# First version of the full adaLN block (SSM and GRU recurrence, top-1 mixture of experts) as one raw five-engine software pipeline with hand-placed semaphores

A Trainium2 kernel in raw Bass, reviewed for correctness before it was run.

## The reference

~~~python
import numpy as np
import jax
import jax.numpy as jnp
def _softmax(x, axis=-1):
    return jax.nn.softmax(x, axis=axis)
def _gelu(x):
    return jax.nn.gelu(x, approximate=True)
def _silu(x):
    return jax.nn.silu(x)
def _sigmoid(x):
    return jax.nn.sigmoid(x)
def _layernorm(x, axis=-1, eps=1e-05):
    m = jnp.mean(x, axis=axis, keepdims=True)
    v = jnp.var(x, axis=axis, keepdims=True)
    return (x - m) / jnp.sqrt(v + eps)
def _scatter_add(tgt, idx, src, axis=0):
    return tgt.at[idx].add(src)
def _segment_sum(src, seg, n):
    return jax.ops.segment_sum(src, seg, n)
kernel_name = 'mk_adaln_d1_jaxref_r8_7c14a1'
def setup_inputs(seed: int=0):
    np.random.seed(seed)
    _w = jnp.asarray
    def _L0_attn_setup():
        import jax, jax.numpy as jnp
        import numpy as np
        DIM, SSM, RNN = (128, 64, 128)
        key = jax.random.key(seed)
        ks = jax.random.split(key, 16)
        s = 0.02
        B, N = (8, 256)
        return {'x': jax.random.normal(ks[0], (B, N, DIM), jnp.float32), 'A': jax.random.normal(ks[1], (SSM, SSM), jnp.float32) * s, 'Bw': jax.random.normal(ks[2], (SSM, DIM), jnp.float32) * s, 'Bb': jnp.zeros((SSM,), jnp.float32), 'Cw': jax.random.normal(ks[3], (DIM, SSM), jnp.float32) * s, 'Cb': jnp.zeros((DIM,), jnp.float32), 'Dw': jax.random.normal(ks[4], (DIM, DIM), jnp.float32) * s, 'Db': jnp.zeros((DIM,), jnp.float32), 'W_ih': jax.random.normal(ks[5], (3 * RNN, DIM), jnp.float32) * s, 'b_ih': jnp.zeros((3 * RNN,), jnp.float32), 'W_hh': jax.random.normal(ks[6], (3 * RNN, RNN), jnp.float32) * s, 'b_hh': jnp.zeros((3 * RNN,), jnp.float32), 'proj_w': jax.random.normal(ks[7], (DIM, RNN), jnp.float32) * s, 'proj_b': jnp.zeros((DIM,), jnp.float32), 'gate_w': jax.random.normal(ks[8], (2, DIM), jnp.float32) * s, 'gate_b': jnp.zeros((2,), jnp.float32)}
    _L0_attn_in = _L0_attn_setup()
    def _L0_ffn_setup():
        import jax, jax.numpy as jnp
        import numpy as np
        B, S, H, E, DFF = (4, 512, 128, 8, 512)
        key = jax.random.key(seed)
        k0, k1, k2, k3 = jax.random.split(key, 4)
        hidden_states = jax.random.normal(k0, (B, S, H), dtype=jnp.float32)
        gate_w = jax.random.normal(k1, (E, H), dtype=jnp.float32) * 0.02
        w1 = jax.random.normal(k2, (E, H, DFF), dtype=jnp.float32) * 0.02
        b1 = jnp.zeros((E, DFF), dtype=jnp.float32)
        w2 = jax.random.normal(k3, (E, DFF, H), dtype=jnp.float32) * 0.02
        b2 = jnp.zeros((E, H), dtype=jnp.float32)
        return {'hidden_states': hidden_states, 'gate_w': gate_w, 'w1': w1, 'b1': b1, 'w2': w2, 'b2': b2}
    _L0_ffn_in = _L0_ffn_setup()
    _L0_c = _w((lambda *s: np.random.randn(*s).astype(np.float32) * 0.05)(8, 128))
    _L0_wmod = _w((lambda *s: np.random.randn(*s).astype(np.float32) * 0.05)(128, 6 * 128) * 128 ** (-0.5))
    _d = {'L0_attn_x': _L0_attn_in['x'], 'L0_attn_A': _L0_attn_in['A'], 'L0_attn_Bw': _L0_attn_in['Bw'], 'L0_attn_Bb': _L0_attn_in['Bb'], 'L0_attn_Cw': _L0_attn_in['Cw'], 'L0_attn_Cb': _L0_attn_in['Cb'], 'L0_attn_Dw': _L0_attn_in['Dw'], 'L0_attn_Db': _L0_attn_in['Db'], 'L0_attn_W_ih': _L0_attn_in['W_ih'], 'L0_attn_b_ih': _L0_attn_in['b_ih'], 'L0_attn_W_hh': _L0_attn_in['W_hh'], 'L0_attn_b_hh': _L0_attn_in['b_hh'], 'L0_attn_proj_w': _L0_attn_in['proj_w'], 'L0_attn_proj_b': _L0_attn_in['proj_b'], 'L0_attn_gate_w': _L0_attn_in['gate_w'], 'L0_attn_gate_b': _L0_attn_in['gate_b'], 'L0_ffn_gate_w': _L0_ffn_in['gate_w'], 'L0_ffn_w1': _L0_ffn_in['w1'], 'L0_ffn_b1': _L0_ffn_in['b1'], 'L0_ffn_w2': _L0_ffn_in['w2'], 'L0_ffn_b2': _L0_ffn_in['b2'], 'L0_c': _L0_c, 'L0_wmod': _L0_wmod}
    _x0 = _d['L0_attn_x']
    _d['L0_attn_x'] = jax.random.normal(jax.random.fold_in(jax.random.key(seed), 1), (8, 512, 128), dtype=_x0.dtype)
    del _x0
    return _d
def reference(L0_attn_x, L0_attn_A, L0_attn_Bw, L0_attn_Bb, L0_attn_Cw, L0_attn_Cb, L0_attn_Dw, L0_attn_Db, L0_attn_W_ih, L0_attn_b_ih, L0_attn_W_hh, L0_attn_b_hh, L0_attn_proj_w, L0_attn_proj_b, L0_attn_gate_w, L0_attn_gate_b, L0_ffn_gate_w, L0_ffn_w1, L0_ffn_b1, L0_ffn_w2, L0_ffn_b2, L0_c, L0_wmod):
    def _L0_attn_ref(x, A, Bw, Bb, Cw, Cb, Dw, Db, W_ih, b_ih, W_hh, b_hh, proj_w, proj_b, gate_w, gate_b):
        import jax, jax.numpy as jnp
        import numpy as np
        DIM, SSM, RNN = (128, 64, 128)
        B, N, D = x.shape
        R = W_hh.shape[1]
        bx = jnp.einsum('bnd,sd->bns', x, Bw) + Bb
        dx = jnp.einsum('bnd,ed->bne', x, Dw) + Db
        gx = jax.nn.sigmoid(jnp.einsum('bnd,gd->bng', x, gate_w) + gate_b)
        ih = jnp.einsum('bnd,rd->bnr', x, W_ih) + b_ih
        bx_t = jnp.swapaxes(bx, 0, 1)
        dx_t = jnp.swapaxes(dx, 0, 1)
        gx_t = jnp.swapaxes(gx, 0, 1)
        ih_t = jnp.swapaxes(ih, 0, 1)
        h_ssm0 = jnp.zeros((B, A.shape[0]), x.dtype)
        h_rnn0 = jnp.zeros((B, R), x.dtype)
        def step(carry, inp):
            h_ssm, h_rnn = carry
            bxt, dxt, gxt, iht = inp
            h_ssm = jax.nn.silu(h_ssm @ A.T + bxt)
            y_ssm = h_ssm @ Cw.T + Cb + dxt
            hh = h_rnn @ W_hh.T + b_hh
            i_r, i_z, i_n = jnp.split(iht, 3, axis=-1)
            h_r, h_z, h_n = jnp.split(hh, 3, axis=-1)
            r = jax.nn.sigmoid(i_r + h_r)
            z = jax.nn.sigmoid(i_z + h_z)
            n = jnp.tanh(i_n + r * h_n)
            h_rnn = (1.0 - z) * n + z * h_rnn
            y_rnn = h_rnn @ proj_w.T + proj_b
            fused = gxt[:, :1] * y_ssm + gxt[:, 1:2] * y_rnn
            return ((h_ssm, h_rnn), fused)
        _, out = jax.lax.scan(step, (h_ssm0, h_rnn0), (bx_t, dx_t, gx_t, ih_t))
        return jnp.swapaxes(out, 0, 1)
    def _L0_ffn_ref(hidden_states, gate_w, w1, b1, w2, b2):
        import jax, jax.numpy as jnp
        import numpy as np
        B, S, H, E, DFF = (4, 512, 128, 8, 512)
        b, s, h = hidden_states.shape
        x = hidden_states.reshape(-1, h)
        gate_logits = x @ gate_w.T
        gate_probs = jax.nn.softmax(gate_logits, axis=-1)
        expert_idx = jnp.argmax(gate_probs, axis=-1)
        expert_w = jnp.take_along_axis(gate_probs, expert_idx[:, None], axis=1)[:, 0]
        out = jnp.zeros_like(x)
        n_experts = w1.shape[0]
        for e in range(n_experts):
            ye = jax.nn.relu(x @ w1[e] + b1[e]) @ w2[e] + b2[e]
            sel = (expert_idx == e)[:, None]
            out = out + jnp.where(sel, ye * expert_w[:, None], 0.0)
        return out.reshape(b, s, h)
    x = L0_attn_x
    mod = (_silu(L0_c) @ L0_wmod).reshape(L0_c.shape[0], 6, 1, -1)
    sa, ca, ga, sb, cb, gb = (mod[:, 0], mod[:, 1], mod[:, 2], mod[:, 3], mod[:, 4], mod[:, 5])
    ga = (2 * (ga >= 0) - 1) * jnp.maximum(jnp.abs(ga), 0.25)
    gb = (2 * (gb >= 0) - 1) * jnp.maximum(jnp.abs(gb), 0.25)
    h = _layernorm(x, axis=-1) * (1 + ca) + sa
    x = x + ga * _L0_attn_ref(h, L0_attn_A, L0_attn_Bw, L0_attn_Bb, L0_attn_Cw, L0_attn_Cb, L0_attn_Dw, L0_attn_Db, L0_attn_W_ih, L0_attn_b_ih, L0_attn_W_hh, L0_attn_b_hh, L0_attn_proj_w, L0_attn_proj_b, L0_attn_gate_w, L0_attn_gate_b)
    h = _layernorm(x, axis=-1) * (1 + cb) + sb
    x = x + gb * _L0_ffn_ref(h, L0_ffn_gate_w, L0_ffn_w1, L0_ffn_b1, L0_ffn_w2, L0_ffn_b2)
    return x
_drawn_inputs = setup_inputs
def setup_inputs(seed=0):
    import zlib
    import numpy as np
    out = dict(_drawn_inputs(seed))
    spreads = {'L0_attn_Bb': (0.0, 0.8),
     'L0_attn_Cb': (0.0, 0.571),
     'L0_attn_Db': (0.0, 0.614),
     'L0_attn_b_ih': (0.0, 0.8),
     'L0_attn_b_hh': (0.0, 0.8),
     'L0_attn_proj_b': (0.0, 0.582),
     'L0_attn_gate_b': (0.0, 0.8),
     'L0_ffn_b1': (0.0, 0.8),
     'L0_ffn_b2': (0.0, 0.8)}
    factors = {'L0_attn_A': 8.0,
     'L0_attn_Bw': 8.0,
     'L0_attn_Cw': 8.0,
     'L0_attn_W_ih': 8.0,
     'L0_attn_W_hh': 8.0,
     'L0_attn_proj_w': 8.0,
     'L0_attn_gate_w': 8.0,
     'L0_ffn_gate_w': 8.0,
     'L0_ffn_w1': 8.0,
     'L0_ffn_w2': 8.0}
    for name, (base, spread) in spreads.items():
        noise = np.random.default_rng([zlib.crc32(name.encode()), seed]).standard_normal(out[name].shape)
        drawn = base * np.exp(spread * noise) if base else spread * noise
        out[name] = jnp.asarray(drawn.astype(out[name].dtype))
    for name, factor in factors.items():
        out[name] = (out[name] * factor).astype(out[name].dtype)
    return out
~~~

## The kernel

A first version; none has passed the check yet.

The kernel processes 32 tiles of 16 time steps by 8 batches and overlaps three stages in each slot: layer norm and input projections of tile c+1, the recurrence of tile c, and the fusion, routing and expert layers of tiles c-1 and c-2. Expert work is cut into 16 small steps that fill the gaps of the serial recurrence. Biases enter PSUM through a nine-row matmul whose operands are an exact three-way bf16 split. The steady state is a 13-turn loop of two slots on every engine, and counting semaphores order each buffer.

~~~python
import concourse.bass as bass
from concourse import mybir
from contextlib import ExitStack
F32 = mybir.dt.float32
BF16 = mybir.dt.bfloat16
ALU = mybir.AluOpType
ACT = mybir.ActivationFunctionType
AX = mybir.AxisListType
P = 128
B = 8
T = 16
NT = 32
SSM = 64
E = 8
FC = 4
EPS = 1e-5
STEP_COLS = 3 * B
KB = 9
W_HH, W_IH, W_B, W_DG = 0, 3 * P, 6 * P, 7 * P
W_PROJ = W_DG + P + 2
W_ROUTE = W_PROJ + P
W_MOD = W_ROUTE + E
W_ALL = W_MOD + 6 * P
BI_GATE, BI_OUT = 0, P
BI_B2 = BI_OUT + 2 * P + 2
BI_ALL = BI_B2 + E * P
C_ID, C_SCORE = 0, P
C_ALL = C_SCORE + E
K_IND, K_ONES, K_MASK = 0, T * STEP_COLS, T * STEP_COLS + P
K_ALL = K_MASK + 3
Y_S, Y_G, Y_R = 0, P, P + 2
FFN0 = 12
LOOP_FIRST, LOOP_TURNS = 4, 13
def adaln_kernel(nc, x, silu_in, weights, ssm_weights, w1, b1, w2, col_bias, bias_a, bias_b,
                 bias_const, const, out):
    ctx = ExitStack()
    with ctx:
        def sb(name, shape, dt=F32):
            return ctx.enter_context(nc.sbuf_tensor(name, shape, dt))
        def bank(name):
            return ctx.enter_context(nc.psum_tensor(name, [P, 512], F32))
        def sem(name):
            return ctx.enter_context(nc.semaphore(name))
        x_sb = sb("x_sb", [P, NT * P])
        w_sb = sb("w_sb", [P, W_ALL])
        ws_sb = sb("ws_sb", [SSM, SSM + P])
        w1_sb = sb("w1_sb", [P, E * FC * P])
        w2_sb = sb("w2_sb", [P, E * FC * P])
        b1_sb = sb("b1_sb", [P, E * FC])
        cb_sb = sb("cb_sb", [P, 3])
        const_sb = sb("const_sb", [P, C_ALL])
        ba_sb = sb("ba_sb", [KB, BI_ALL])
        bb_sb = sb("bb_sb", [KB, BI_ALL])
        bc_sb = sb("bc_sb", [KB, K_ALL])
        part_f = sb("part_f", [KB, BI_ALL])
        part_b = sb("part_b", [KB, BI_ALL], BF16)
        bias_bf = sb("bias_bf", [KB, BI_ALL], BF16)
        ind_bf = sb("ind_bf", [KB, T * STEP_COLS], BF16)
        ones_bf = sb("ones_bf", [KB, P], BF16)
        ct_sb = sb("ct_sb", [P, B])
        ct_sig = sb("ct_sig", [P, B])
        ct_tok = sb("ct_tok", [P, P])
        mod = sb("mod", [P, 6 * P])
        mod_a = sb("mod_a", [P, 2 * P])
        mod_s = sb("mod_s", [P, 2 * P])
        h_hist = sb("h_hist", [P, 2, P])
        s_hist = sb("s_hist", [SSM, 2, P])
        in_sb = sb("in_sb", [P, 2, P])
        sig_sb = sb("sig_sb", [P, 2, STEP_COLS])
        a1_sb = sb("a1_sb", [P, 2, B])
        a2_sb = sb("a2_sb", [P, 2, B])
        zh_sb = sb("zh_sb", [P, 2, B])
        n_sb = sb("n_sb", [P, 2, B])
        v_sb = sb("v_sb", [P, 2, B])
        eps = sb("eps", [P, 1])
        half = sb("half", [P, 1])
        st1 = sb("st1", [P, 6])
        ve1 = sb("ve1", [P, 1])
        ve2 = sb("ve2", [P, 1])
        mv1 = sb("mv1", [P, 2])
        rs1 = sb("rs1", [P, 1])
        xn1 = sb("xn1", [P, P])
        xc1 = sb("xc1", [P, P])
        h1 = sb("h1", [P, P])
        h1T = sb("h1T", [P, 2, P])
        g_sb = sb("g_sb", [P, 2])
        yr_sb = sb("yr_sb", [P, P])
        mix = sb("mix", [P, P])
        mixg = sb("mixg", [P, P])
        x1_sb = sb("x1_sb", [P, 2, P])
        st2 = sb("st2", [P, 6])
        mv2 = sb("mv2", [P, 2])
        rs2 = sb("rs2", [P, 1])
        xn2 = sb("xn2", [P, P])
        xc2 = sb("xc2", [P, P])
        h2 = sb("h2", [P, P])
        h2T = sb("h2T", [P, 2, P])
        lmax = sb("lmax", [P, 1])
        ld = sb("ld", [P, E])
        sp = sb("sp", [P, E])
        sn = sb("sn", [P, E])
        rn = sb("rn", [P, E])
        ex = sb("ex", [P, E])
        esum = sb("esum", [P, 1])
        prob = sb("prob", [P, 1])
        score = sb("score", [P, E])
        top = sb("top", [P, 1])
        sel = sb("sel", [P, 2, E])
        hid_a = sb("hid_a", [P, 2, P])
        hid_b = sb("hid_b", [P, 2, P])
        acc = sb("acc", [P, 2, P])
        accg = sb("accg", [P, P])
        o_sb = sb("o_sb", [P, 2, P])
        gate_bank = [bank("gate_bank0"), bank("gate_bank1")]
        hn_bank = bank("hn_bank")
        hid_bank = [bank("hid_bank_a"), bank("hid_bank_b")]
        y_bank = [bank("y_bank0"), bank("y_bank1")]
        work = bank("work")
        c_loaded, s_loaded, m_loaded = sem("c_loaded"), sem("s_loaded"), sem("m_loaded")
        x0_loaded, w_loaded, x_loaded = sem("x0_loaded"), sem("w_loaded"), sem("x_loaded")
        w1_loaded, w2_loaded = sem("w1_loaded"), sem("w2_loaded")
        bias_step, bias_ready = sem("bias_step"), sem("bias_ready")
        ct_sig_done, ct_done, ct_ready = sem("ct_sig_done"), sem("ct_done"), sem("ct_ready")
        mod_filled, mod_copied, mod_step, mod_ready = (
            sem("mod_filled"), sem("mod_copied"), sem("mod_step"), sem("mod_ready"))
        state_zeroed, half_set = sem("state_zeroed"), sem("half_set")
        rz_ready, hn_ready, sig_ready = sem("rz_ready"), sem("hn_ready"), sem("sig_ready")
        a1_done, a2_ready, hs_ready, zh_done = sem("a1_done"), sem("a2_ready"), sem("hs_ready"), sem("zh_done")
        tanh_ready, v_done, h_ready = sem("tanh_ready"), sem("v_done"), sem("h_ready")
        ve1_done, ve2_done, rs1_ready, rs2_ready = sem("ve1_done"), sem("ve2_done"), sem("rs1_ready"), sem("rs2_ready")
        ln1_step, ln1_ready, h1_step, h1_ready = sem("ln1_step"), sem("ln1_ready"), sem("h1_step"), sem("h1_ready")
        h1T_filled, h1T_ready, in_filled, in_ready = (
            sem("h1T_filled"), sem("h1T_ready"), sem("in_filled"), sem("in_ready"))
        y_filled, gates_ready, yr_ready, mix_ready = (
            sem("y_filled"), sem("gates_ready"), sem("yr_ready"), sem("mix_ready"))
        mixg_done, x1_ready, ln2_step, ln2_ready = sem("mixg_done"), sem("x1_ready"), sem("ln2_step"), sem("ln2_ready")
        h2_step, h2_ready, h2T_filled, h2T_ready = sem("h2_step"), sem("h2_ready"), sem("h2T_filled"), sem("h2T_ready")
        logits_filled, lmax_done, ld_ready, sp_ready = (
            sem("logits_filled"), sem("lmax_done"), sem("ld_ready"), sem("sp_ready"))
        route_step, sel_ready = sem("route_step"), sem("sel_ready")
        w1a_ready, w1b_ready, relu_a_ready, relu_b_ready = (
            sem("w1a_ready"), sem("w1b_ready"), sem("relu_a_ready"), sem("relu_b_ready"))
        w2_done, acc_done, accg_done, o_ready, stored = (
            sem("w2_done"), sem("acc_done"), sem("accg_done"), sem("o_ready"), sem("stored"))
        def ge(eng, s, n):
            if not isinstance(n, int) or n > 0:
                eng.wait_ge(s, n)
        def exists(tile):
            return not isinstance(tile, int) or 0 <= tile < NT
        def slots(eng, slot):
            for c in range(LOOP_FIRST):
                slot(c, c % 2)
            with eng.Fori(0, LOOP_TURNS) as i:
                for q in range(2):
                    slot(i * 2 + (LOOP_FIRST + q), q)
            for c in range(LOOP_FIRST + 2 * LOOP_TURNS, NT + 2):
                slot(c, c % 2)
        def ffn_steps(c, q, t, lag):
            n = t - FFN0 - lag
            back = 0
            while n < 0:
                n += T
                back += 1
            return c - 1 - back, (q + 1 + back) % 2, n
        def prev(q, t):
            return (q, (t - 1) * B) if t else (1 - q, (T - 1) * B)
        def gate_cols(t, g, n=1):
            return slice(t * STEP_COLS + g * B, t * STEP_COLS + (g + n) * B)
        def gate_tile(q, g):
            return gate_bank[q][:, 0:T * STEP_COLS].rearrange("p (t g b) -> p t g b", g=3, b=B)[:, :, g, :]
        mod_sa, mod_ca, mod_ga, mod_sb, mod_cb, mod_gb = (mod[:, k * P:(k + 1) * P] for k in range(6))
        ident = const_sb[:, C_ID:C_ID + P]
        ones_tok = ones_bf[:, :]
        block = ctx.enter_context(nc.Block())
        @block.sync
        def _(eng):
            eng.dma_start(ct_sb[:, :], silu_in[:, :]).then_inc(c_loaded, 16)
            eng.dma_start(x_sb[:, 0:P], x[:, 0:P]).then_inc(x0_loaded, 16)
            eng.dma_start(const_sb[:, :], const[:, :]).then_inc(s_loaded, 16)
            eng.dma_start(ws_sb[:, :], ssm_weights[:, :]).then_inc(s_loaded, 16)
            eng.dma_start(cb_sb[:, :], col_bias[:, :]).then_inc(s_loaded, 16)
            eng.dma_start(b1_sb[:, :], b1[:, :]).then_inc(s_loaded, 16)
            eng.dma_start(x_sb[:, P:], x[:, P:]).then_inc(x_loaded, 16)
            eng.dma_start(w1_sb[:, :], w1[:, :]).then_inc(w1_loaded, 16)
            eng.dma_start(w2_sb[:, :], w2[:, :]).then_inc(w2_loaded, 16)
            def slot(c, q):
                j = c - 2
                if exists(j):
                    ge(eng, o_ready, j + 1)
                    if isinstance(j, int):
                        dst = out[:, j * P:(j + 1) * P]
                    else:
                        dst = out[:, bass.ds(j * P, P)]
                    eng.dma_start(dst, o_sb[:, q, :]).then_inc(stored, 16)
            slots(eng, slot)
            eng.wait_ge(stored, 16 * NT)
        @block.gpsimd
        def _(eng):
            eng.memset(h_hist[:, 1, (T - 1) * B:], 0.0).then_inc(state_zeroed, 1)
            eng.memset(s_hist[:, 1, (T - 1) * B:], 0.0).then_inc(state_zeroed, 1)
            eng.memset(half[:, :], -0.5).then_inc(half_set, 1)
            eng.memset(eps[:, :], EPS).then_inc(half_set, 1)
            eng.wait_ge(half_set, 2)
            def rstd(j, mv, ve, rs, step, ve_done, rs_ready):
                ge(eng, step, 2 * j + 2)
                nc.gpsimd.tensor_tensor(ve[:, :], mv[:, 1:2], eps[:, :], ALU.add).then_inc(ve_done, 1)
                ge(eng, ve_done, j + 1)
                nc.gpsimd.tensor_tensor(rs[:, :], ve[:, :], half[:, :], ALU.pow).then_inc(rs_ready, 1)
            def pre(j):
                rstd(j, mv1, ve1, rs1, ln1_step, ve1_done, rs1_ready)
                if isinstance(j, int) and j == 0:
                    eng.wait_ge(mod_ready, 1)
                ge(eng, ln1_ready, j + 1)
                ge(eng, h1T_filled, j)
                nc.gpsimd.tensor_tensor(xc1[:, :], xn1[:, :], mod_ca, ALU.mult).then_inc(h1_step, 1)
                ge(eng, h1_step, j + 1)
                nc.gpsimd.tensor_tensor(h1[:, :], xc1[:, :], mod_sa, ALU.add).then_inc(h1_ready, 1)
            def slot(c, q):
                if exists(c + 1):
                    pre(c + 1)
                j = c - 1
                if exists(j):
                    ge(eng, mix_ready, j + 1)
                    nc.gpsimd.tensor_tensor(mixg[:, :], mix[:, :], mod_ga, ALU.mult).then_inc(mixg_done, 1)
                    ge(eng, mixg_done, j + 1)
                    xs = x_sb[:, j * P:(j + 1) * P] if isinstance(j, int) else x_sb[:, bass.ds(j * P, P)]
                    nc.gpsimd.tensor_tensor(x1_sb[:, 1 - q, :], mixg[:, :], xs, ALU.add).then_inc(x1_ready, 1)
                    rstd(j, mv2, ve2, rs2, ln2_step, ve2_done, rs2_ready)
                    ge(eng, ln2_ready, j + 1)
                    nc.gpsimd.tensor_tensor(xc2[:, :], xn2[:, :], mod_cb, ALU.mult).then_inc(h2_step, 1)
                    ge(eng, h2_step, j + 1)
                    nc.gpsimd.tensor_tensor(h2[:, :], xc2[:, :], mod_sb, ALU.add).then_inc(h2_ready, 1)
                j = c - 2
                if exists(j):
                    ge(eng, acc_done, E * (j + 1))
                    nc.gpsimd.tensor_tensor(accg[:, :], acc[:, q, :], mod_gb, ALU.mult).then_inc(accg_done, 1)
                    ge(eng, accg_done, j + 1)
                    ge(eng, stored, 16 * (j - 1))
                    nc.gpsimd.tensor_tensor(o_sb[:, q, :], accg[:, :], x1_sb[:, q, :], ALU.add).then_inc(o_ready, 1)
            pre(0)
            slots(eng, slot)
        @block.scalar
        def _(eng):
            eng.dma_start(w_sb[:, W_MOD:], weights[:, W_MOD:]).then_inc(m_loaded, 16)
            eng.dma_start(ba_sb[:, :], bias_a[:, :]).then_inc(w_loaded, 16)
            eng.dma_start(bb_sb[:, :], bias_b[:, :]).then_inc(w_loaded, 16)
            eng.dma_start(bc_sb[:, :], bias_const[:, :]).then_inc(w_loaded, 16)
            eng.dma_start(w_sb[:, 0:W_MOD], weights[:, 0:W_MOD]).then_inc(w_loaded, 16)
            eng.wait_ge(c_loaded, 16)
            nc.scalar.activation(ct_sig[:, :], ct_sb[:, :], ACT.Sigmoid).then_inc(ct_sig_done, 1)
            for k in range(2):
                eng.wait_ge(mod_filled, k + 1)
                nc.scalar.copy(mod[:, k * 3 * P:(k + 1) * 3 * P], gate_bank[k][:, 0:3 * P]).then_inc(mod_copied, 1)
            def pre_transposed(j, q):
                ge(eng, h1T_filled, j + 1)
                nc.scalar.copy(h1T[:, q, :], work[:, 0:P]).then_inc(h1T_ready, 1)
            def pre_input(j, q):
                ge(eng, in_filled, j + 1)
                nc.scalar.activation(in_sb[:, q, :], work[:, 0:P], ACT.Identity,
                                     bias=cb_sb[:, 0:1]).then_inc(in_ready, 1)
            def slot(c, q):
                for t in range(T):
                    g = c * T + t
                    if exists(c):
                        ge(eng, rz_ready, g + 1)
                        nc.scalar.activation(sig_sb[:, t % 2, :], gate_bank[q][:, gate_cols(t, 0, 3)],
                                             ACT.Sigmoid).then_inc(sig_ready, 1)
                    j, jq, s = ffn_steps(c, q, t, 1)
                    if exists(j):
                        ge(eng, w1a_ready, j * T + s + 1)
                        ge(eng, w2_done, j * T + s - 1)
                        u = s // 2 * FC + s % 2 * 2
                        nc.scalar.activation(hid_a[:, s % 2, :], hid_bank[0][:, 0:P], ACT.Relu,
                                             bias=b1_sb[:, u:u + 1]).then_inc(relu_a_ready, 1)
                    if exists(c + 1):
                        if t == 6:
                            pre_transposed(c + 1, 1 - q)
                        if t == 8:
                            pre_input(c + 1, 1 - q)
                    j = c - 1
                    if exists(j):
                        if t == 2:
                            ge(eng, y_filled, j + 1)
                            nc.scalar.activation(g_sb[:, :], work[:, Y_G:Y_G + 2], ACT.Sigmoid).then_inc(gates_ready, 1)
                            ge(eng, gates_ready, j + 1)
                            nc.scalar.activation(yr_sb[:, :], work[:, Y_R:Y_R + P], ACT.Copy,
                                                 scale=g_sb[:, 1:2]).then_inc(yr_ready, 1)
                        if t == 11:
                            ge(eng, h2T_filled, j + 1)
                            nc.scalar.copy(h2T[:, 1 - q, :], work[:, 0:P]).then_inc(h2T_ready, 1)
                        if t == 14:
                            ge(eng, ld_ready, j + 1)
                            ge(eng, sel_ready, j)
                            nc.scalar.activation(sp[:, :], ld[:, :], ACT.Sigmoid).then_inc(sp_ready, 1)
                            nc.scalar.activation(sn[:, :], ld[:, :], ACT.Sigmoid, scale=-1.0).then_inc(sp_ready, 1)
                    if exists(c):
                        ge(eng, a2_ready, g + 1)
                        nc.scalar.activation(n_sb[:, t % 2, :], a2_sb[:, t % 2, :], ACT.Tanh).then_inc(tanh_ready, 1)
            pre_transposed(0, 0)
            pre_input(0, 0)
            slots(eng, slot)
        @block.vector
        def _(eng):
            eng.wait_ge(ct_sig_done, 1)
            nc.vector.tensor_tensor(ct_sig[:, :], ct_sig[:, :], ct_sb[:, :], ALU.mult).then_inc(ct_done, 1)
            eng.wait_ge(ct_done, 1)
            nc.vector.tensor_copy(ct_tok[:, :].rearrange("p (t b) -> p t b", b=B),
                                  ct_sig[:, :].unsqueeze(1).to_broadcast([P, T, B])).then_inc(ct_ready, 1)
            def layer_norm(j, xs, st, mv, rs, xn, step, rs_ready, ready, part):
                if part == 0:
                    nc.vector.bn_stats(st[:, :], xs).then_inc(step, 1)
                if part == 1:
                    if isinstance(j, int):
                        ge(eng, step, 2 * j + 1)
                    nc.vector.bn_aggr(mv[:, :], st[:, :]).then_inc(step, 1)
                if part == 2:
                    ge(eng, rs_ready, j + 1)
                    nc.vector.tensor_scalar(xn[:, :], xs, mv[:, 0:1], rs[:, 0:1],
                                            ALU.subtract, ALU.mult).then_inc(ready, 1)
            def pre(j, part):
                xs = x_sb[:, j * P:(j + 1) * P] if isinstance(j, int) else x_sb[:, bass.ds(j * P, P)]
                if part == 2:
                    ge(eng, h1_step, j)
                layer_norm(j, xs, st1, mv1, rs1, xn1, ln1_step, rs1_ready, ln1_ready, part)
            eng.wait_ge(x0_loaded, 16)
            for part in range(3):
                pre(0, part)
            eng.wait_ge(mod_copied, 2)
            pair = mod[:, :].rearrange("p (s k n) -> p s k n", k=3, n=P)
            ma = mod_a[:, :].rearrange("p (s n) -> p s n", n=P)
            ms = mod_s[:, :].rearrange("p (s n) -> p s n", n=P)
            nc.vector.tensor_scalar(pair[:, :, 1, :], pair[:, :, 1, :], 1.0, None, ALU.add).then_inc(mod_step, 1)
            nc.vector.tensor_scalar(ms, pair[:, :, 2, :], 0.0, 2.0, ALU.is_ge, ALU.mult).then_inc(mod_step, 1)
            nc.vector.scalar_tensor_tensor(out=ma, in0=pair[:, :, 2, :], scalar=-1.0, in1=pair[:, :, 2, :],
                                           op0=ALU.mult, op1=ALU.max).then_inc(mod_step, 1)
            eng.wait_ge(mod_step, 3)
            nc.vector.tensor_scalar(ma, ma, 0.25, None, ALU.max).then_inc(mod_step, 1)
            eng.wait_ge(mod_step, 4)
            nc.vector.scalar_tensor_tensor(out=pair[:, :, 2, :], in0=ms, scalar=-1.0, in1=ma,
                                           op0=ALU.add, op1=ALU.mult).then_inc(mod_ready, 1)
            eng.wait_ge(w_loaded, 64)
            n = 0
            def step(ins):
                nonlocal n
                n += 1
                ins.then_inc(bias_step, 1)
                eng.wait_ge(bias_step, n)
            step(nc.vector.tensor_tensor(part_f[:, :], ba_sb[:, :], bb_sb[:, :], ALU.add))
            for k in range(3):
                mask = bc_sb[:, K_MASK + k:K_MASK + k + 1]
                step(nc.vector.tensor_copy(part_b[:, :], part_f[:, :]))
                if k == 0:
                    step(nc.vector.tensor_scalar(bias_bf[:, :], part_b[:, :], mask, None, ALU.mult))
                else:
                    step(nc.vector.scalar_tensor_tensor(out=bias_bf[:, :], in0=part_b[:, :], scalar=mask,
                                                        in1=bias_bf[:, :], op0=ALU.mult, op1=ALU.add))
                if k < 2:
                    step(nc.vector.tensor_tensor(part_f[:, :], part_f[:, :], part_b[:, :], ALU.subtract))
            step(nc.vector.tensor_copy(ind_bf[:, :], bc_sb[:, K_IND:K_IND + T * STEP_COLS]))
            nc.vector.tensor_copy(ones_bf[:, :], bc_sb[:, K_ONES:K_ONES + P]).then_inc(bias_ready, 1)
            eng.wait_ge(s_loaded, 64)
            eng.wait_ge(x_loaded, 16)
            eng.wait_ge(state_zeroed, 2)
            def route(j, jq, t):
                if t == 13:
                    ge(eng, logits_filled, j + 1)
                    nc.vector.reduce_max(lmax[:, :], work[:, 0:E], AX.X).then_inc(lmax_done, 1)
                    ge(eng, lmax_done, j + 1)
                    nc.vector.tensor_scalar(ld[:, :], work[:, 0:E], lmax[:, 0:1], None,
                                            ALU.subtract).then_inc(ld_ready, 1)
                if t == 14:
                    ge(eng, ld_ready, j + 1)
                    nc.vector.scalar_tensor_tensor(out=score[:, :], in0=ld[:, :], scalar=0.0,
                                                   in1=const_sb[:, C_SCORE:C_SCORE + E],
                                                   op0=ALU.is_ge, op1=ALU.mult).then_inc(route_step, 1)
                    ge(eng, route_step, 6 * j + 1)
                    nc.vector.reduce_max(top[:, :], score[:, :], AX.X).then_inc(route_step, 1)
                if t == 15:
                    ge(eng, sp_ready, 2 * j + 2)
                    nc.vector.reciprocal(rn[:, :], sn[:, :]).then_inc(route_step, 1)
                    ge(eng, route_step, 6 * j + 3)
                    nc.vector.tensor_tensor(ex[:, :], sp[:, :], rn[:, :], ALU.mult).then_inc(route_step, 1)
                    ge(eng, route_step, 6 * j + 4)
                    nc.vector.reduce_sum(esum[:, :], ex[:, :], AX.X).then_inc(route_step, 1)
                    ge(eng, route_step, 6 * j + 5)
                    nc.vector.reciprocal(prob[:, :], esum[:, :]).then_inc(route_step, 1)
                    ge(eng, route_step, 6 * j + 6)
                    nc.vector.tensor_scalar(sel[:, jq, :], score[:, :], top[:, 0:1], prob[:, 0:1],
                                            ALU.is_equal, ALU.mult).then_inc(sel_ready, 1)
            def slot(c, q):
                for t in range(T):
                    g = c * T + t
                    pq, pc = prev(q, t)
                    k = t % 2
                    cols = slice(t * B, (t + 1) * B)
                    if exists(c):
                        ge(eng, sig_ready, g + 1)
                        ge(eng, hn_ready, g + 1)
                        if t == 0:
                            ge(eng, in_ready, c + 1)
                        nc.vector.scalar_tensor_tensor(out=a1_sb[:, k, :], in0=hn_bank[:, 0:B],
                                                       scalar=cb_sb[:, 1:2], in1=sig_sb[:, k, 0:B],
                                                       op0=ALU.add, op1=ALU.mult).then_inc(a1_done, 1)
                        ge(eng, a1_done, g + 1)
                        nc.vector.tensor_tensor(a2_sb[:, k, :], a1_sb[:, k, :], in_sb[:, q, cols],
                                                ALU.add).then_inc(a2_ready, 1)
                        nc.vector.tensor_tensor(s_hist[:, q, cols], gate_bank[q][0:SSM, gate_cols(t, 2)],
                                                sig_sb[0:SSM, k, 2 * B:3 * B], ALU.mult).then_inc(hs_ready, 1)
                        ge(eng, h_ready, g)
                        if not isinstance(c, int):
                            if t == 1:
                                ge(eng, ln1_step, 2 * c + 3)
                            if t == 6:
                                ge(eng, ln2_step, 2 * c - 1)
                        nc.vector.tensor_tensor(zh_sb[:, k, :], sig_sb[:, k, B:2 * B],
                                                h_hist[:, pq, pc:pc + B], ALU.mult).then_inc(zh_done, 1)
                    j, jq, s = ffn_steps(c, q, t, 1)
                    if exists(j):
                        ge(eng, w1b_ready, j * T + s + 1)
                        ge(eng, w2_done, j * T + s - 1)
                        u = s // 2 * FC + s % 2 * 2 + 1
                        nc.vector.tensor_scalar(hid_b[:, s % 2, :], hid_bank[1][:, 0:P], b1_sb[:, u:u + 1], 0.0,
                                                ALU.add, ALU.max).then_inc(relu_b_ready, 1)
                    j, jq, s = ffn_steps(c, q, t, 4)
                    if exists(j) and s % 2 == 0:
                        e = s // 2
                        ge(eng, w2_done, j * T + 2 * e + 2)
                        if e == 0:
                            ge(eng, sel_ready, j + 1)
                            ge(eng, o_ready, j - 1)
                            nc.vector.tensor_scalar(acc[:, jq, :], y_bank[0][:, 0:P], sel[:, jq, 0:1], None,
                                                    ALU.mult).then_inc(acc_done, 1)
                        else:
                            ge(eng, acc_done, E * j + e)
                            nc.vector.scalar_tensor_tensor(out=acc[:, jq, :], in0=y_bank[e % 2][:, 0:P],
                                                           scalar=sel[:, jq, e:e + 1], in1=acc[:, jq, :],
                                                           op0=ALU.mult, op1=ALU.add).then_inc(acc_done, 1)
                    if exists(c + 1) and t in (0, 1, 3):
                        pre(c + 1, min(t, 2))
                    j = c - 1
                    if exists(j):
                        if t == 3:
                            ge(eng, yr_ready, j + 1)
                            ge(eng, mixg_done, j)
                            nc.vector.scalar_tensor_tensor(out=mix[:, :], in0=work[:, Y_S:Y_S + P],
                                                           scalar=g_sb[:, 0:1], in1=yr_sb[:, :],
                                                           op0=ALU.mult, op1=ALU.add).then_inc(mix_ready, 1)
                        if t in (5, 6, 8):
                            if t == 5:
                                ge(eng, x1_ready, j + 1)
                            if t == 8:
                                ge(eng, h2_step, j)
                            layer_norm(j, x1_sb[:, 1 - q, :], st2, mv2, rs2, xn2, ln2_step, rs2_ready, ln2_ready, min(t - 5, 2))
                        if t >= 13:
                            route(j, 1 - q, t)
                    if exists(c):
                        ge(eng, tanh_ready, g + 1)
                        nc.vector.scalar_tensor_tensor(out=v_sb[:, k, :], in0=sig_sb[:, k, B:2 * B], scalar=-1.0,
                                                       in1=n_sb[:, k, :], op0=ALU.add, op1=ALU.mult).then_inc(v_done, 1)
                        ge(eng, zh_done, g + 1)
                        ge(eng, v_done, g + 1)
                        nc.vector.tensor_tensor(h_hist[:, q, cols], zh_sb[:, k, :], v_sb[:, k, :],
                                                ALU.subtract).then_inc(h_ready, 1)
            slots(eng, slot)
        @block.tensor
        def _(eng):
            mm = nc.tensor.matmul
            eng.wait_ge(ct_ready, 1)
            eng.wait_ge(m_loaded, 16)
            for k in range(2):
                mm(gate_bank[k][:, 0:3 * P], ct_tok[:, :], w_sb[:, W_MOD + k * 3 * P:W_MOD + (k + 1) * 3 * P],
                   start=True, stop=True).then_inc(mod_filled, 1)
            def pre(j, q, part):
                if part == 0:
                    ge(eng, h1_ready, j + 1)
                    nc.tensor.transpose(work[:, 0:P], h1[:, :], ident).then_inc(h1T_filled, 1)
                if part == 1:
                    ge(eng, h1T_ready, j + 1)
                    mm(work[:, 0:P], w_sb[:, W_IH + 2 * P:W_IH + 3 * P], h1T[:, q, :],
                       start=True, stop=True).then_inc(in_filled, 1)
                if part == 2:
                    mm(gate_bank[q][:, 0:T * STEP_COLS], bias_bf[:, BI_GATE:BI_GATE + P], ind_bf[:, :],
                       start=True, stop=True, skip_group_check=True)
                if part in (3, 4, 5):
                    g = part - 3
                    w = (W_IH, W_IH + P, W_B)[g]
                    mm(gate_tile(q, g), w_sb[:, w:w + P], h1T[:, q, :],
                       start=False, stop=True, skip_group_check=True)
            eng.wait_ge(s_loaded, 64)
            pre(0, 0, 0)
            eng.wait_ge(w_loaded, 64)
            eng.wait_ge(bias_ready, 1)
            eng.wait_ge(mod_copied, 2)
            for part in range(1, 6):
                pre(0, 0, part)
            eng.wait_ge(state_zeroed, 2)
            def state_space(q, t, pq, pc):
                mm(gate_bank[q][0:SSM, gate_cols(t, 2)], ws_sb[:, 0:SSM], s_hist[:, pq, pc:pc + B],
                   start=False, stop=True, skip_group_check=True)
            state_space(0, 0, 1, (T - 1) * B)
            loaded = []
            def slot(c, q):
                for t in range(T):
                    g = c * T + t
                    pq, pc = prev(q, t)
                    if exists(c):
                        ge(eng, h_ready, g)
                        h = h_hist[:, pq, pc:pc + B]
                        mm(gate_bank[q][:, gate_cols(t, 0)], w_sb[:, W_HH:W_HH + P], h,
                           start=False, stop=True, skip_group_check=True)
                        mm(gate_bank[q][:, gate_cols(t, 1)], w_sb[:, W_HH + P:W_HH + 2 * P], h,
                           start=False, stop=True, skip_group_check=True).then_inc(rz_ready, 1)
                        mm(hn_bank[:, 0:B], w_sb[:, W_HH + 2 * P:W_HH + 3 * P], h,
                           start=True, stop=True).then_inc(hn_ready, 1)
                    j, jq, s = ffn_steps(c, q, t, 2)
                    if exists(j):
                        if not loaded:
                            eng.wait_ge(w2_loaded, 16)
                            loaded.append(1)
                        e = s // 2
                        y = y_bank[e % 2][:, 0:P]
                        if s % 2 == 0:
                            ge(eng, acc_done, E * j + e - 1)
                            mm(y, ones_tok, bias_bf[:, BI_B2 + e * P:BI_B2 + (e + 1) * P], start=True, stop=False)
                        u = (e * FC + s % 2 * 2) * P
                        ge(eng, relu_a_ready, j * T + s + 1)
                        mm(y, hid_a[:, s % 2, :], w2_sb[:, u:u + P], start=False, stop=False)
                        ge(eng, relu_b_ready, j * T + s + 1)
                        mm(y, hid_b[:, s % 2, :], w2_sb[:, u + P:u + 2 * P], start=False,
                           stop=s % 2 == 1).then_inc(w2_done, 1)
                    j = c - 1
                    if exists(j):
                        jq = 1 - q
                        if t == 0:
                            ge(eng, ld_ready, j)
                            mm(work[:, 0:2 * P + 2], ones_tok, bias_bf[:, BI_OUT:BI_OUT + 2 * P + 2],
                               start=True, stop=False)
                            mm(work[:, 0:P + 2], h1T[:, jq, :], w_sb[:, W_DG:W_DG + P + 2], start=False, stop=False)
                        if t == 1:
                            mm(work[:, Y_R:Y_R + P], h_hist[:, jq, :], w_sb[:, W_PROJ:W_PROJ + P],
                               start=False, stop=False)
                            mm(work[:, Y_S:Y_S + P], s_hist[:, jq, :], ws_sb[:, SSM:SSM + P],
                               start=False, stop=True).then_inc(y_filled, 1)
                        if t == 10:
                            ge(eng, h2_ready, j + 1)
                            if exists(c + 1):
                                ge(eng, in_ready, c + 2)
                            nc.tensor.transpose(work[:, 0:P], h2[:, :], ident).then_inc(h2T_filled, 1)
                        if t == 12:
                            ge(eng, h2T_ready, j + 1)
                            mm(work[:, 0:E], h2T[:, jq, :], w_sb[:, W_ROUTE:W_ROUTE + E],
                               start=True, stop=True).then_inc(logits_filled, 1)
                    if exists(c + 1):
                        if t == 5:
                            ge(eng, mix_ready, c)
                            pre(c + 1, 1 - q, 0)
                        if 7 <= t <= 11:
                            pre(c + 1, 1 - q, t - 6)
                    nt = t + 1
                    recur = exists(c) and (nt < T or exists(c + 1))
                    if recur:
                        ge(eng, hs_ready, g + 1)
                    j, jq, s = ffn_steps(c, q, t, 0)
                    if exists(j):
                        if len(loaded) < 2 and not loaded:
                            eng.wait_ge(w1_loaded, 16)
                        if s == 0:
                            ge(eng, h2T_ready, j + 1)
                        u = (s // 2 * FC + s % 2 * 2) * P
                        ge(eng, relu_a_ready, j * T + s)
                        mm(hid_bank[0][:, 0:P], w1_sb[:, u:u + P], h2T[:, jq, :],
                           start=True, stop=True).then_inc(w1a_ready, 1)
                    if recur:
                        state_space(q if nt < T else 1 - q, nt % T, q, t * B)
                    if exists(j):
                        ge(eng, relu_b_ready, j * T + s)
                        mm(hid_bank[1][:, 0:P], w1_sb[:, u + P:u + 2 * P], h2T[:, jq, :],
                           start=True, stop=True).then_inc(w1b_ready, 1)
            slots(eng, slot)
def kernel(**inputs):
    import numpy as np
    import concourse.bacc as bacc
    from concourse.bass_utils import run_bass_kernel_spmd
    a = {k.removeprefix("L0_"): np.asarray(v) for k, v in inputs.items()}
    f32 = np.float32
    def zeros(*shape):
        return np.zeros(shape, f32)
    x = a["attn_x"].reshape(B, NT, T, P).transpose(2, 0, 1, 3).reshape(P, NT * P)
    bw = zeros(P, P)
    bw[:, 0:SSM] = a["attn_Bw"].T
    weights = np.concatenate([a["attn_W_hh"].T, a["attn_W_ih"].T, bw, a["attn_Dw"].T, a["attn_gate_w"].T,
                              a["attn_proj_w"].T, a["ffn_gate_w"].T, a["wmod"]], axis=1)
    ssm_weights = np.concatenate([a["attn_A"].T, a["attn_Cw"].T], axis=1)
    w1 = a["ffn_w1"].transpose(1, 0, 2).reshape(P, E * FC * P)
    w2 = a["ffn_w2"].reshape(E, FC, P, P).transpose(2, 0, 1, 3).reshape(P, E * FC * P)
    b1 = a["ffn_b1"].reshape(E * FC, P).T
    col_bias = np.stack([a["attn_b_ih"][2 * P:], a["attn_b_hh"][2 * P:], zeros(P)], axis=1)
    def rows(gates, out_row, b2):
        r = zeros(3, BI_ALL)
        r[:, BI_GATE:BI_GATE + P] = gates
        r[:, BI_OUT:BI_OUT + 2 * P + 2] = out_row
        r[:, BI_B2:] = b2
        return np.concatenate([r, r, r], axis=0)
    bb = zeros(P)
    bb[0:SSM] = a["attn_Bb"]
    bias_a = rows(np.stack([a["attn_b_ih"][0:P], a["attn_b_ih"][P:2 * P], bb]),
                  np.concatenate([a["attn_Cb"], a["attn_gate_b"], a["attn_proj_b"]]), a["ffn_b2"].reshape(-1))
    bias_b = rows(np.stack([a["attn_b_hh"][0:P], a["attn_b_hh"][P:2 * P], zeros(P)]),
                  np.concatenate([a["attn_Db"], zeros(2), zeros(P)]), zeros(E * P))
    bias_const = zeros(KB, K_ALL)
    for part in range(3):
        for g in range(3):
            row = 3 * part + g
            bias_const[row, K_IND:K_ONES].reshape(T, 3, B)[:, g, :] = 1.0
            bias_const[row, K_MASK + part] = 1.0
        bias_const[3 * part, K_ONES:K_ONES + P] = 1.0
    const = zeros(P, C_ALL)
    const[:, C_ID:C_ID + P] = np.eye(P, dtype=f32)
    const[:, C_SCORE:C_SCORE + E] = np.arange(E, 0, -1, dtype=f32)
    arrays = dict(x=x, silu_in=a["c"].T, weights=weights, ssm_weights=ssm_weights, w1=w1, b1=b1, w2=w2,
                  col_bias=col_bias, bias_a=bias_a, bias_b=bias_b, bias_const=bias_const, const=const)
    nc = bacc.Bacc("TRN2", target_bir_lowering=False, num_devices=1)
    feeds, args = {}, []
    for name, array in arrays.items():
        array = np.ascontiguousarray(array)
        feeds[f"in_{name}"] = array
        args.append(nc.dram_tensor(f"in_{name}", array.shape, mybir.dt.from_np(array.dtype),
                                   kind="ExternalInput").ap())
    args.append(nc.dram_tensor("out_0", (P, NT * P), F32, kind="ExternalOutput").ap())
    adaln_kernel(nc, *args)
    r = run_bass_kernel_spmd(nc, [feeds], core_ids=[0])
    o = np.asarray(r.results[0]["out_0"]).reshape(T, B, NT, P)
    return np.ascontiguousarray(o.transpose(1, 2, 0, 3).reshape(B, NT * T, P))
~~~

## The check

The check is the build for the chip, then a run in the instruction-level simulator with its race detector on. The run must end, and the outputs must be finite and agree with the reference within bounds. The ways it can end:

A. it passes
B. a data race: two accesses to the same memory (SBUF, PSUM or DRAM) that nothing orders, a PSUM bank conflict among them
C. a semaphore race: a wait that different increments can meet, or an increment or clear that is not ordered with a wait and can change what the wait sees
D. deadlock or hang: instructions wait on each other for ever, whether the build finds the cycle, the simulator stops, or the run times out
E. NaN or inf turns up in an output or on the way
F. wrong values: finite, but they differ from the reference by more than the check allows
G. a read of memory that was never written or still holds another tile's data, or an access out of bounds
H. the build refuses the kernel: no space, an operand or instruction that the hardware rules do not allow, or a check of the builder such as low-precision accumulation
I. the chip stops the program with an error

## The review, before the run

**Recurrence banks.** `state_space` writes step t+1 of `gate_bank[q]` only after `ge(eng, hs_ready, g + 1)`. By then ScalarE's sigmoid and VectorE's `s_hist` read of step t are over. The r and z matmuls wait for `h_ready`, and ScalarE waits for `rz_ready`. Projections of tile c+1 go to the other gate bank, whose last readers precede `h_ready >= 16c`. `hn_bank` is ordered the same way. Safe.

**`work` bank.** It serves y at t=0–3, h1 transpose at 5–6, input gate at 7–8, h2 transpose at 10–11 and logits at 12–13. The guards are `ld_ready`, `mix_ready`, `h1T_ready`, `in_ready` and `h2T_ready`. At c=1, t=0 there is no direct wait, but `h_ready >= 16` follows ScalarE's earlier `pre_input(1)`. At c=32 the recurrence waits vanish. There `relu_b_ready >= 484` at t=1 comes from a VectorE instruction issued after the last `h_hist` write, so the projection is covered.

**Expert pipeline.** `w2_done >= j*T+s-1` frees `hid_a` and `hid_b` of step s-2. `acc_done >= E*j+e-1` frees the y bank of expert e-2. `acc` waits for `w2_done >= j*T+2e+2`. Each of these waits for work of an earlier step, so no cycle appears. `h2T`, `sel` and `acc` have matching parity.

**Same-engine dependencies.** `a1_done`, `zh_done`, `v_done`, `route_step` (six per tile), `mixg_done`, `h1_step`, `ve1_done` and `gates_ready` cover the reads after writes. In the loop the `bn_aggr` waits move to the start of t=1 (`2 * c + 3`) and t=6 (`2 * c - 1`). Both counts match and both come after the `bn_stats`. `h2` has no direct wait on its transpose, but `mix_ready` implies it.

**Load semaphores.** `s_loaded` and `w_loaded` each take four DMAs, and every wait asks for the full 64. The other load semaphores each take one DMA. None is ambiguous.

**Store semaphore, the place of least trust.** All 32 stores increment the single semaphore `stored` by 16. SyncE issues store j after `ge(eng, o_ready, j + 1)` alone and never waits for an earlier store. GpSimd reuses `o_sb[:, q, :]` after `ge(eng, stored, 16 * (j - 1))`.

For j=2 that wait is `stored >= 16`, meant to prove store 0 finished. `o_ready` has already reached 2 in GpSimd's previous slot, so store 1 may also be in flight. Sixteen increments can come from a mixture of both stores while store 0 still reads the half about to be overwritten. The same holds for every later tile.

The Trainium skill's "DMA: Bandwidth & Descriptors" says that DMAs from one issuing engine need not complete in order and asks for one semaphore per in-flight slot. A slot lasts much longer than a store, so values would probably be right in simulated time. A detector that reasons from ordering would still object. One semaphore per parity would close it.

**Numerics and layout.** The GRU algebra `zh - (z-1)n`, SiLU, modulation order, sign-preserving clamp, first-index tie break and `sigmoid(x)/sigmoid(-x) = exp(x)` agree with the reference. Bias rows count once, because `ones_bf` is set only in rows 0, 3 and 6. Padding in `bw` keeps the unused half of the third gate at zero. The initial state is zeroed and waited for.

**Build.** Eight banks exactly fill PSUM, and SBUF is far from full. Small doubts are the three-dimensional `gate_tile` output against a two-dimensional moving operand, `ACT.Copy` with a pointer scale, GpSimd `pow`, and the `work` group being closed by a matmul on fewer columns than opened it.

Chances: A 0.27, B 0.09, C 0.47, D 0.03, E 0.01, F 0.03, G 0.02, H 0.07, I 0.01.

Forecast: C

## The result

The version failed with a semaphore race.

~~~text
SemaphoreRace: Pool (I-257) waits for semaphore $167 stored >= 16, which can be met by SP (I-62) (incremented it to 16) and also by SP (I-64) (incremented it to 32): on hardware the wait may pass after either.
~~~

## The repair

A later version passed the same check. Against the failing version:

~~~diff
--- before.py
+++ after.py
@@ -141,7 +141,8 @@
         w1a_ready, w1b_ready, relu_a_ready, relu_b_ready = (
             sem("w1a_ready"), sem("w1b_ready"), sem("relu_a_ready"), sem("relu_b_ready"))
         w2_done, acc_done, accg_done, o_ready, stored = (
-            sem("w2_done"), sem("acc_done"), sem("accg_done"), sem("o_ready"), sem("stored"))
+            sem("w2_done"), sem("acc_done"), sem("accg_done"), sem("o_ready"),
+            [sem("stored0"), sem("stored1")])
         def ge(eng, s, n):
             if not isinstance(n, int) or n > 0:
                 eng.wait_ge(s, n)
@@ -149,12 +150,12 @@
             return not isinstance(tile, int) or 0 <= tile < NT
         def slots(eng, slot):
             for c in range(LOOP_FIRST):
-                slot(c, c % 2)
+                slot(c, c % 2, c // 2)
             with eng.Fori(0, LOOP_TURNS) as i:
                 for q in range(2):
-                    slot(i * 2 + (LOOP_FIRST + q), q)
+                    slot(i * 2 + (LOOP_FIRST + q), q, i + LOOP_FIRST // 2)
             for c in range(LOOP_FIRST + 2 * LOOP_TURNS, NT + 2):
-                slot(c, c % 2)
+                slot(c, c % 2, c // 2)
         def ffn_steps(c, q, t, lag):
             n = t - FFN0 - lag
             back = 0
@@ -183,7 +184,7 @@
             eng.dma_start(x_sb[:, P:], x[:, P:]).then_inc(x_loaded, 16)
             eng.dma_start(w1_sb[:, :], w1[:, :]).then_inc(w1_loaded, 16)
             eng.dma_start(w2_sb[:, :], w2[:, :]).then_inc(w2_loaded, 16)
-            def slot(c, q):
+            def slot(c, q, pair):
                 j = c - 2
                 if exists(j):
                     ge(eng, o_ready, j + 1)
@@ -191,9 +192,10 @@
                         dst = out[:, j * P:(j + 1) * P]
                     else:
                         dst = out[:, bass.ds(j * P, P)]
-                    eng.dma_start(dst, o_sb[:, q, :]).then_inc(stored, 16)
+                    eng.dma_start(dst, o_sb[:, q, :]).then_inc(stored[q], 16)
             slots(eng, slot)
-            eng.wait_ge(stored, 16 * NT)
+            for q in range(2):
+                eng.wait_ge(stored[q], 16 * NT // 2)
         @block.gpsimd
         def _(eng):
             eng.memset(h_hist[:, 1, (T - 1) * B:], 0.0).then_inc(state_zeroed, 1)
@@ -215,7 +217,7 @@
                 nc.gpsimd.tensor_tensor(xc1[:, :], xn1[:, :], mod_ca, ALU.mult).then_inc(h1_step, 1)
                 ge(eng, h1_step, j + 1)
                 nc.gpsimd.tensor_tensor(h1[:, :], xc1[:, :], mod_sa, ALU.add).then_inc(h1_ready, 1)
-            def slot(c, q):
+            def slot(c, q, pair):
                 if exists(c + 1):
                     pre(c + 1)
                 j = c - 1
@@ -233,9 +235,10 @@
                 j = c - 2
                 if exists(j):
                     ge(eng, acc_done, E * (j + 1))
+                    ge(eng, o_ready, j)
                     nc.gpsimd.tensor_tensor(accg[:, :], acc[:, q, :], mod_gb, ALU.mult).then_inc(accg_done, 1)
                     ge(eng, accg_done, j + 1)
-                    ge(eng, stored, 16 * (j - 1))
+                    ge(eng, stored[q], pair * 16 - 16)
                     nc.gpsimd.tensor_tensor(o_sb[:, q, :], accg[:, :], x1_sb[:, q, :], ALU.add).then_inc(o_ready, 1)
             pre(0)
             slots(eng, slot)
@@ -258,7 +261,7 @@
                 ge(eng, in_filled, j + 1)
                 nc.scalar.activation(in_sb[:, q, :], work[:, 0:P], ACT.Identity,
                                      bias=cb_sb[:, 0:1]).then_inc(in_ready, 1)
-            def slot(c, q):
+            def slot(c, q, pair):
                 for t in range(T):
                     g = c * T + t
                     if exists(c):
@@ -387,7 +390,7 @@
                     ge(eng, route_step, 6 * j + 6)
                     nc.vector.tensor_scalar(sel[:, jq, :], score[:, :], top[:, 0:1], prob[:, 0:1],
                                             ALU.is_equal, ALU.mult).then_inc(sel_ready, 1)
-            def slot(c, q):
+            def slot(c, q, pair):
                 for t in range(T):
                     g = c * T + t
                     pq, pc = prev(q, t)
@@ -499,7 +502,7 @@
                    start=False, stop=True, skip_group_check=True)
             state_space(0, 0, 1, (T - 1) * B)
             loaded = []
-            def slot(c, q):
+            def slot(c, q, pair):
                 for t in range(T):
                     g = c * T + t
                     pq, pc = prev(q, t)
~~~

## Why

**The fault.** Every store of the output raises one semaphore: `eng.dma_start(dst, o_sb[:, q, :]).then_inc(stored, 16)`. SyncE issues store j after `ge(eng, o_ready, j + 1)` and never waits for an earlier store before issuing the next. GpSimd reuses half `q` of `o_sb` after `ge(eng, stored, 16 * (j - 1))`. That count is meant to say that stores 0 to j-2 have finished, the last of them having read the same half. The total cannot say which stores supplied it.

**The message, counted out.** In GpSimd's slot, j is c-2. At c=2 the threshold is -16 and at c=3 it is 0, both Python integers, so `ge` emits no wait. The first `stored` wait with effect is at c=4, j=2, q=0, the first half of the first loop turn. Its threshold is 16, the value in the message.

Before GpSimd reaches it, it has issued the `o_sb` additions for tiles 0 and 1, in the straight slots c=2 and c=3. Their increments bring `o_ready` to 2, and `o_ready >= 2` is all that store 1 needs. So store 0 (half 0) and store 1 (half 1) can both be in flight.

In the simulated run the increments landed as 16 and then 32, which fits I-62 as store 0 and I-64 as store 1. The message does not take that order as fixed: the wait may pass after either. If some engines have finished both stores and others have not finished store 0, a mixture of the two stores' increments meets `stored >= 16` while store 0 may still be reading half 0. The same reasoning applies up to j=31: the threshold counts j-1 stores, and store j-1 may be outstanding besides them.

**What removes it.** Three changes work together.

- `stored` becomes one semaphore per half, and the store increments `stored[q]`.
- GpSimd waits with `ge(eng, stored[q], pair * 16 - 16)`. With c = 2·pair + q, exactly pair-1 earlier stores used this half. At c=4, pair is 2 and the threshold 16, which only store 0 can supply.
- `slots` passes `pair`, written `i + LOOP_FIRST // 2` in the loop.

This is a cure. Store 2 needs `o_ready >= 3`, hence tile 2's write to `o_sb`, which follows the wait for store 0. Each semaphore therefore has at most one store in flight, and each threshold has one possible set of increments.

The final wait becomes 256 on each semaphore. Sixteen stores per half raise each by 256, so the kernel still waits for all 32.

**Lines that do not bear on the reported race.** The extra `pair` parameter in the ScalarE, VectorE and TensorE slots only matches the new call.

The added `ge(eng, o_ready, j)` concerns another buffer. It makes the previous tile's addition, which reads `accg`, finish before `accg` is written again. In the old code, for tile 31 (c=33), `acc_done` reaches back, through VectorE's `ge(eng, o_ready, j - 1)`, only to the addition of tile j-2. Apart from that, the reuse for tile 31 rested on GpSimd's program order; for the earlier tiles GpSimd's own wait on `mixg_done` in the same slot comes after the previous tile's addition and covers it.

**Not settled.** The failing run printed one report, and the passing version has both changes. Whether the semaphore split alone would pass, or whether the check would then object to `accg`, is not shown by either run.

## On a chip

It could do harm: the Trainium skill's page "DMA: Bandwidth & Descriptors" says that DMAs of one issuing engine need not finish in order, and that engine completions of a later DMA can fill the count awaited for an earlier one, as observed on trn2. Here `stored >= 16` could pass with part of tile 0 unread in half 0, and tile 2's result could then be stored in tile 0's place for those partitions. How often the timing of this kernel would allow it is not shown.

## The review in hindsight

The review forecast the right letter and named the semaphore and the threshold that the tool reported, with the line and the tile they belong to. The deciding step was "`o_ready` has already reached 2 in GpSimd's previous slot, so store 1 may also be in flight." It asked what the issue of the next store waits for, found only `o_ready`, and so did not take the count as proof of which store had finished. Its proposed cure, one semaphore per parity, is the one the repair uses.

Two weaknesses remain. "A slot lasts much longer than a store" was stated without a count, and nothing printed measures it. The list of semaphores in the same-engine paragraph claims only to cover "the reads after writes". It leaves out `accg_done`, and the paragraph does not ask what orders the next write of `accg` after the previous tile's read. The repair adds a wait exactly there. Tracing `acc_done` back to `ge(eng, o_ready, j - 1)` would have shown that, for tile 31, this chain stops one tile short. Whether the check minds that is not shown.

## What to carry to other kernels

When a double buffer is drained by DMA, list all DMAs that can be in flight at the moment of each wait, and ask whether a later one could supply the awaited count. If so, reaching that running total on one semaphore does not prove that the earlier transfer has finished, even when a single queue issues both. Give each buffer half its own semaphore, recount the threshold per half, and check that the next DMA on that semaphore cannot be issued before the wait has passed. Recount the final drain as well.
